# A change to a kernel

A Trainium2 kernel in raw Bass. Each change is traced through the code before it is run; then its result is given, and at the end why.

## The inputs

The reference program's inputs, by name, type and shape:

~~~text
L0_attn_x: float32 [2, 2048, 256]
L0_attn_Wq: float32 [256, 2048]
L0_attn_Wk: float32 [256, 2048]
L0_attn_Wv: float32 [256, 2048]
L0_attn_Wo: float32 [2048, 256]
L0_attn_betas: float32 [1, 16, 1, 128]
L0_ffn_gate_w: float32 [32, 256]
L0_ffn_gate_bias: float32 [32]
L0_ffn_w1: float32 [32, 256, 128]
L0_ffn_w2: float32 [32, 128, 256]
L0_ffn_w3: float32 [32, 256, 128]
L0_ffn_shared_gate: float32 [256, 256]
L0_ffn_shared_up: float32 [256, 256]
L0_ffn_shared_down: float32 [256, 256]
~~~

## The kernel

This version passes the check below. Parts that the changes do not touch are left out, as marked.

~~~python
import math
import concourse.bass as bass
from concourse import mybir
from contextlib import ExitStack
fp32 = mybir.dt.float32
fp32r = mybir.dt.float32r
u32 = mybir.dt.uint32
i32 = mybir.dt.int32
ALU = mybir.AluOpType
ACT = mybir.ActivationFunctionType
AX = mybir.AxisListType
B, S, D = 2, 2048, 256
H, DK = 16, 128
SEG = 64
BLK = 2 * SEG
NBLK = S // BLK
NC = D // 128
HG = 4
NG = H // HG
# ... lines 20 to 27 left out
CAP = 2 * (256 * TOPK // E)
# ... lines 29 to 44 left out
    def link(ins, alone=False):
# ... lines 46 to 51 left out
def layer(nc, ctx, io, scratch, out):
# ... lines 53 to 69 left out
    NT = NBLK * NG
# ... lines 71 to 88 left out
    with ExitStack() as first:
        w_hi, w_lo = (first.enter_context(nc.sbuf_tensor(name, [128, NG, 3, NC, HG * DK], fp32r))
                      for name in ("w_hi", "w_lo"))
    shared_place = sb("shared_place", [128, 2 * NG * 3 * NC * HG * DK])
    with ExitStack() as first:
        xt_hi, xt_lo = (first.enter_context(nc.sbuf_tensor(name, [128, NC, 2, BLK], fp32r))
                        for name in ("xt_hi", "xt_lo"))
        step_place = first.enter_context(nc.sbuf_tensor("step_place", [128, STEP_PLACE], fp32))
    expert_place = sb("expert_place", [128, STEP_PLACE + 2 * NC * 2 * BLK])
    w_land = shared_place[:, NG * 3 * NC * HG * DK:].rearrange(
        "p (g m c n) -> p g m c n", g=NG, m=3, c=NC)
# ... lines 100 to 115 left out
    first_picks = shared_place[:, NG * 3 * NC * HG * DK:NG * 3 * NC * HG * DK + PART]
    first_kept = shared_place[:, NG * 3 * NC * HG * DK + PART:NG * 3 * NC * HG * DK + PART + CAP]
# ... lines 118 to 207 left out
    names = ("w_hi_done w_lo_done bt_arrived bt_exp bt_ready bt_stored "
# ... lines 209 to 211 left out
             "q_mm k_mm v_mm s_mm kt_mm pt_mm numk_mm numq_mm upd_mm av_mm att_mm "
             "q_raw q_parts q_sig k_raw k_parts k_sig v_ready vb_ready vo_ready ksig_ready "
# ... lines 214 to 231 left out
    ROUNDS = CAP // 8
# ... lines 233 to 242 left out
    GATE_STEPS, PICK_STEP, STATS_STEPS, NEWTONS = 20, 15, 5, 3
    LN_STEPS = STATS_STEPS + 3 * NEWTONS
    def blocks(eng, body):
        for blk in range(NBLK):
# ... lines 247 to 249 left out
    def _(sp):
# ... lines 251 to 257 left out
        def load_betas(n):
            if n:
                sp.wait_ge(s["vb_ready"], 2 * n)
            g = n % NG
# ... lines 262 to 282 left out
        def load_picks():
            sp.wait_ge(s["pickv_stored"], 16 * B * (NBLK - 2))
            sp.wait_ge(s["v_mm"], 2 * (NT - NG + 1))
# ... lines 286 to 290 left out
        def body(blk, first, last):
            n = blk * NG
            if last:
                load_picks()
            load_betas(n + 1)
            if first:
                load_x(1)
                for g in range(2, NG):
# ... lines 299 to 315 left out
            if not first:
                store_columns(blk)
            if last:
                shared_loads()
            load_betas(n + 3)
            if not first:
                load_res(blk)
            if last:
                more_columns()
            if not last:
# ... lines 326 to 328 left out
            if not first:
                store_routing(blk)
                if not last:
# ... lines 332 to 389 left out
        def shared_loads():
            sp.wait_ge(s["v_mm"], 2 * (NT - NG + 2))
# ... lines 392 to 396 left out
        def more_columns():
            sp.wait_ge(s["v_mm"], 2 * (NT - NG + 3))
# ... lines 399 to 427 left out
        for k in range(NK):
            for b in range(B):
                sp.dma_start(yt[:, k * YB:(k + 1) * YB, b, :], y[:, k * YB:(k + 1) * YB, b, :]
                             ).then_inc(acc_arrived[k], 16)
        def store(lo, hi):
            for b in range(B):
                sp.dma_start(o[:, lo:hi, b, :], acc[:, lo:hi, b, :]).then_inc(s2["out_stored"], 16)
        for k in range(NK - 1):
            sp.wait_ge(s2["y_added"], k + 1)
            store(k * YB, (k + 1) * YB)
        sp.wait_ge(s2["y_added"], NK)
        store((NK - 1) * YB, NBLK - TG)
        for k in range(NBLK - TG, NBLK):
            sp.wait_ge(s2["acc_ready"], k + 1)
            store(k, k + 1)
        sp.wait_ge(s2["out_stored"], 16 * B * (NK + TG))
    @block.gpsimd
    def _(pool):
        nc.gpsimd.memset(ident[:, :], 0.0).then_inc(s["ident_ready"], 1)
        for i in range(2):
            nc.gpsimd.memset(by_piece[i][:, :], 0.0).then_inc(s["ident_ready"], 1)
        pool.wait_ge(s["ident_ready"], 3)
        nc.gpsimd.affine_select(out=ident[:, :], in_=ident[:, :], compare_op=ALU.not_equal,
                                fill=1.0, base=0, pattern=[[-1, 128]], channel_multiplier=1
                                ).then_inc(s["ident_ready"], 1)
        for i in range(2):
            nc.gpsimd.affine_select(out=by_piece[i][:, :], in_=by_piece[i][:, :],
                                    compare_op=ALU.not_equal, fill=1.0, base=-SEG * i,
                                    pattern=[[-SEG + 2 * SEG * i, 2], [-1, PIECES], [-PIECES, QR]],
                                    channel_multiplier=1).then_inc(s["ident_ready"], 1)
        nc.gpsimd.memset(mask[:, :], 0.0).then_inc(s["const_ready"], 1)
        pool.wait_ge(s["const_ready"], 1)
        for half in range(2):
            rows = ROWS[half]
            nc.gpsimd.affine_select(out=mask[rows, :], in_=mask[rows, :], compare_op=ALU.is_ge,
                                    fill=MASKED, base=0, pattern=[[-1, SEG]],
                                    channel_multiplier=1).then_inc(s["const_ready"], 1)
        pool.wait_ge(s["const_ready"], 3)
        for b in range(B):
            nc.gpsimd.iota(desc[b * E:(b + 1) * E, :], pattern=[[-1, BLK]], base=N - b * S,
                           channel_multiplier=0, allow_small_or_imprecise_dtypes=True
                           ).then_inc(s["desc_ready"], 1)
        def values_kept(n, seg):
            pool.wait_ge(s["v_ready"], 2 * n + seg + 1)
            pool.wait_ge(s["rows_arrived"], 16 * (n + 1))
            if n:
                pool.wait_ge(s["upd_mm"], 2 * (n - 1) + seg + 1)
            nc.gpsimd.tensor_tensor(dl[seg][:, :, 0:DK], val[:, seg, :, :], beta_rows[:, :, :],
# ... lines 476 to 482 stand in the diff
        pool.wait_ge(s["desc_ready"], B)
        nc.gpsimd.iota(junk[:, :], pattern=[[0, NB], [128, 2]], base=N, channel_multiplier=1,
                       allow_small_or_imprecise_dtypes=True).then_inc(s2["id_ready"], 1)
        nc.gpsimd.memset(first_half[:, :], 0.0).then_inc(s2["id_ready"], 1)
        pool.wait_ge(s2["id_ready"], 2)
        nc.gpsimd.memset(first_half[HALF[0], :], 1.0).then_inc(s2["id_ready"], 1)
        nc.gpsimd.iota(spare[:, :], pattern=[[1, CAP]], base=0, channel_multiplier=0,
                       allow_small_or_imprecise_dtypes=True).then_inc(s2["id_ready"], 1)
        pool.wait_ge(s2["id_ready"], 4)
        pool.wait_ge(s["zero_ready"], 2)
        for seg in range(2):
            values_kept(0, seg)
        for seg in range(2):
            values_attended(0, seg)
        def body(blk, first, last):
            for g in range(NG):
                n = blk * NG + g
                nxt = not (last and g == NG - 1)
                pool.wait_ge(s["s_max"], n + 1)
                nc.gpsimd.tensor_tensor(sm[:, :, :], sm[:, :, :],
                                        smx[:, :].unsqueeze(2).to_broadcast([128, T, SEG]),
                                        ALU.subtract).then_inc(s["s_shifted"], 1)
                pool.wait_ge(s["s_inv"], 2 * n + 2)
                nc.gpsimd.tensor_tensor(sm[:, :, :], sm[:, :, :],
                                        sinv[:, :].unsqueeze(2).to_broadcast([128, T, SEG]),
                                        ALU.mult).then_inc(s["p_ready"], 1)
                if nxt:
                    for seg in range(2):
                        values_kept(n + 1, seg)
                    for seg in range(2):
                        values_attended(n + 1, seg)
        blocks(pool, body)
        pool.wait_ge(s["gate_step"], GATE_STEPS * NBLK)
        last_rows = scratch["rows"][0:N, :].rearrange("(b n p) d -> n p b d", b=B, p=BLK)
        pool.dma_start(last_rows[NBLK - 1:NBLK].rearrange("n p b d -> p (n b) d"), xrow[:, :, :]
                       ).then_inc(s2["last_row_stored"], 16)
        pool.wait_ge(s["row_stored"], 16 * NBLK)
        pool.wait_ge(s2["last_row_stored"], 16)
        pool.wait_ge(s["zeroed"], 16 * (NBLK + 1))
        pool.wait_ge(s2["top_step"], 4 * ROUNDS + 3)
        pool.dma_start(scratch["toks"], idxf[:, 2, :]).then_inc(s2["toks_stored"], 16)
        def gather(p):
            if p >= RB:
                pool.wait_ge(s2["t_mm"], p - RB + 1)
                pool.wait_ge(s2["wc_ready"], (p - RB) // 2 + 1)
            pool.indirect_dma_start(
                out=rows_in[:, p % RB, :], out_offset=None, in_=scratch["rows"],
                in_offset=bass.IndirectOffsetOnAxis(ap=idx[:, p:p + 1], axis=0),
# ... lines 531 to 558 left out
    def _(act):
        act.dma_start(betas, io["betas"].rearrange("a h b d -> (a h b) d")
                      ).then_inc(s["bt_arrived"], 16)
        def split_hi(g, i):
            m = FIRST[i]
            act.wait_ge(w_arrived[m], 16 * (g + 1))
            nc.scalar.activation(w_hi[:, g, m, :, :].rearrange("p c n -> p (c n)"),
                                 w_land[:, g, m, :, :].rearrange("p c n -> p (c n)"), ACT.Copy
                                 ).then_inc(s["w_hi_done"], 1)
# ... lines 568 to 592 left out
        def values(n, seg):
            act.wait_ge(s["v_mm"], 2 * n + seg + 1)
            if n:
                act.wait_ge(s["vo_ready"], 2 * (n - 1) + seg + 1)
            nc.scalar.activation(val[:, seg, :, :].rearrange("p j d -> p (j d)"),
                                 seg_bank[seg][:, :], ACT.Copy).then_inc(s["v_ready"], 1)
# ... lines 599 to 603 left out
                                 bank_p[h][:, :], ACT.Copy).then_inc(s["ksig_ready"], 1)
        def read_out(n, seg):
            act.wait_ge(s["rdq_ready"], 2 * n + seg + 1)
            act.wait_ge(s["rdk_ready"], 4 * n + 2 * seg + (2 if 2 * n + seg + 1 < 2 * NT else 1))
            to = am[0][:, n % 2] if seg == 0 else am[1][:, 0]
            for j in range(HG):
                if j == H3 and 2 * n + seg + 1 < 2 * NT:
                    act.wait_ge(s["dl_ready"], 2 * n + seg + 1)
                t, at = chain(1, j)
                r = HG + (j + 1) % HG
                ins = nc.scalar.activation(to[:, j, :], t[:, at:at + DK], ACT.Copy,
                                           scale=rd[:, seg, r:r + 1])
            ins.then_inc(s["am_ready"], 1)
        def attended(n, g, blk):
            if blk is not None:
                act.wait_ge(s["wo_used"], PIECES // WC * blk)
            for seg in range(2):
                act.wait_ge(s["att_mm"], 2 * n + seg + 1)
                rows = att[:, :, :].rearrange("p a (s g m) -> p a s g m", s=2, m=HG * QR)
                nc.scalar.activation(
                    rows[:, :, seg, g, :], seg_bank[seg][:, :].rearrange("p (a m) -> p a m", m=HG * QR),
                    ACT.Copy).then_inc(s["att_ready"], 1)
        xt_hi_part(1)
        for i in range(3):
            split_hi(0, i)
        act.wait_ge(s["bt_arrived"], 16)
        nc.scalar.activation(bt[0], betas, ACT.Exp, scale=-1.0).then_inc(s["bt_exp"], 1)
        for h in range(2):
            keys(0, h)
        act.wait_ge(s["gwt_mm"], 1)
        nc.scalar.activation(gwt[:, :, :], bank_s[:, 0:NC * E], ACT.Copy
                             ).then_inc(s["gwt_ready"], 1)
        for seg in range(2):
            values(0, seg)
        for h in range(2):
            queries(0, h)
        for i in range(3):
            split_hi(1, i)
        for h in range(2):
            key_rows(0, h)
        def body(blk, first, last):
            for g in range(NG):
                n = blk * NG + g
                nxt = not (last and g == NG - 1)
                read_out(n, 0)
                if nxt:
                    for h in range(2):
                        keys(n + 1, h)
# ... lines 652 to 657 stand in the diff
                    attended(n - 1, (g - 1) % NG, None if first or g == 0 else blk)
# ... lines 659 to 664 stand in the diff
                    x_turn(blk + 2)
                read_out(n, 1)
                if nxt:
                    values(n + 1, 0)
                act.wait_ge(s["pt_mm"], n + 1)
                nc.scalar.activation(pt[:, :, :, :].rearrange("p j s q -> p (j s q)"),
# ... lines 671 to 679 stand in the diff
                    act.wait_ge(s["v_mm"], 2 * (n + 2))
                    xt_hi_part(blk + 2)
                if nxt:
                    for h in range(2):
                        key_rows(n + 1, h)
        def logits_exp(blk):
            act.wait_ge(s["lg_mm"], blk)
            nc.scalar.activation(eg[:, :, :], bank_a[:, 0:B * E], ACT.Exp, scale=-1.0
                                 ).then_inc(s["lg_exp"], 1)
        def side_x1t(blk):
            act.wait_ge(s["x1t_mm"], blk)
            nc.scalar.activation(turned[:, :], bank_v[:, :], ACT.Copy).then_inc(s["x1t_ready"], 1)
        def shared_silu(g, fc):
            act.wait_ge(s2["g_mm"], FC * g + fc + 1)
            if g:
                act.wait_ge(s2["sh_ready"], FC * (g - 1) + fc + 1)
            nc.scalar.activation(sil[:, fc, :], bank_g[fc][:, :], ACT.Silu
                                 ).then_inc(s2["sil_ready"], 1)
        blocks(act, body)
        attended(NT - 1, NG - 1, None)
        for part in (0, 2):
            ins = nc.scalar.activation(merge[:, :, part, CAP:128],
                                       ident[:, CAP:128].unsqueeze(1).to_broadcast([128, MB, CAP]),
                                       ACT.Copy)
        ins.then_inc(s2["ident_kept"], 1)
        shared_silu(0, 1)
        side_x1t(NBLK)
        logits_exp(NBLK)
        for g in range(1, FRONT):
            for fc in range(FC):
                shared_silu(g, fc)
        def columns(p):
            act.wait_ge(s2["t_mm"], p + 1)
            if p >= 2:
                act.wait_ge(s2["h_mm"], p - 1)
            nc.scalar.activation(rt[:, p % 2, :, :], bank_t[:, 0:NC * 128], ACT.Copy
                                 ).then_inc(s2["rt_ready"], 1)
        def silu(p):
            act.wait_ge(s2["h_mm"], p + 1)
            if p:
                act.wait_ge(s2["hh_ready"], p)
            nc.scalar.activation(hs[:, :], bank_h[p % 2][:, 0:F], ACT.Silu
                                 ).then_inc(s2["silu_ready"], 1)
        def hidden_columns(p):
            act.wait_ge(s2["ht_mm"], p + 1)
            if p:
                act.wait_ge(s2["y_mm"], p)
            nc.scalar.activation(ht[:, :], bank_ht[:, 0:128], ACT.Copy).then_inc(s2["ht_ready"], 1)
# ... lines 728 to 747 left out
    def _(dve):
        def split_lo(g, i):
            m = FIRST[i]
            dve.wait_ge(s["w_hi_done"], 3 * g + i + 1)
            nc.vector.tensor_tensor(w_lo[:, g, m, :, :].rearrange("p c n -> p (c n)"),
                                    w_land[:, g, m, :, :].rearrange("p c n -> p (c n)"),
                                    w_hi[:, g, m, :, :].rearrange("p c n -> p (c n)")
                                    .bitcast(fp32), ALU.subtract).then_inc(s["w_lo_done"], 1)
# ... lines 756 to 792 left out
            dve.wait_ge(s["xt_hi_ready"], count)
            nc.vector.tensor_tensor(xt_lo[:, :, :, :].rearrange("p c s t -> p (c s t)"),
                                    bank_v[:, :] if count == 1 else x_cols,
                                    xt_hi[:, :, :, :].rearrange("p c s t -> p (c s t)")
                                    .bitcast(fp32), ALU.subtract).then_inc(s["xt_lo_ready"], 1)
        def sigma_q(n, h):
            dve.wait_ge(s["q_parts"], 2 * (2 * n + h + 1))
            t = sigq[:, n % 2, HB * h:HB * h + HB, :, :, :].rearrange("p j s b t -> p (j s b t)")
            nc.vector.scalar_tensor_tensor(out=t, in0=t, scalar=1.0, in1=bank_p[h][:, :],
                                           op0=ALU.min, op1=ALU.add).then_inc(s["q_sig"], 1)
        def sigma_k(n, h):
            dve.wait_ge(s["k_parts"], 2 * (2 * n + h + 1))
            t = sigk[:, n % 2, HB * h:HB * h + HB, :, :, :].rearrange("p j s b t -> p (j s b t)")
            nc.vector.scalar_tensor_tensor(out=t, in0=t, scalar=1.0, in1=bank_p[h][:, :],
                                           op0=ALU.min, op1=ALU.add).then_inc(s["k_sig"], 1)
        def delta(n, seg, more=True):
            dve.wait_ge(s["numk_mm"], 2 * n + seg + 1)
            if more:
                nc.vector.reciprocal(rd[:, seg, 0:H3], chain_k[:, DK:DK + (H3 - 1) * ZC + 1:ZC]
                                     ).then_inc(s["rdk_ready"], 1)
            nc.vector.reciprocal(rd[:, seg, H3:H3 + 2], chain_3[:, DK:DK + ZC + 1:ZC]
                                 ).then_inc(s["rdk_ready"], 1)
            dve.wait_ge(s["numq_mm"], 2 * n + seg + 1)
            nc.vector.reciprocal(rd[:, seg, H3 + 2:2 * HG], chain_q[:, DK:DK + (H3 - 1) * ZC + 1:ZC]
                                 ).then_inc(s["rdq_ready"], 1)
            if not more:
                return
            dve.wait_ge(s["rdk_ready"], 4 * n + 2 * seg + 2)
            dve.wait_ge(s["vb_ready"], 2 * n + seg + 1)
            dve.wait_ge(s["vo_ready"], 2 * n + seg + 1)
            for j in range(HG):
                t, at = chain(0, j)
                ins = nc.vector.scalar_tensor_tensor(
                    out=dl[seg][:, j, 0:DK], in0=t[:, at:at + DK], scalar=rd[:, seg, j:j + 1],
                    in1=dl[seg][:, j, 0:DK], op0=ALU.mult, op1=ALU.subtract)
            ins.then_inc(s["dl_ready"], 1)
        def state_last(n, g, seg):
            dve.wait_ge(s["upd_mm"], 2 * n + seg + 1)
            for b in range(B):
                m = mem[:, HG * g + H3, b, :]
                ins = nc.vector.tensor_tensor(m, m, change(b, H3), ALU.subtract)
            ins.then_inc(s["mem3_ready"], 1)
        def state(n, g, seg):
            dve.wait_ge(s["upd_mm"], 2 * n + seg + 1)
            for b in range(B):
                m = mem[:, HG * g:HG * g + H3, b, :]
                ins = nc.vector.tensor_tensor(
                    m, m, (chain_k, chain_q)[b][:, 0:H3 * ZC].rearrange("p (j z) -> p j z", j=H3),
# ... lines 841 to 848 stand in the diff
                                        ).then_inc(s["att_summed"], 1)
        def residual(blk):
            dve.wait_ge(s["wo_used"], PIECES // WC * blk)
            dve.wait_ge(s["x1_stored"], 16 * blk)
            dve.wait_ge(s["xres_arrived"], 16 * blk)
            nc.vector.tensor_tensor(x1.rearrange("p b d -> p (b d)"), bank_v[:, :], turned[:, :],
                                    ALU.add).then_inc(s["x1_ready"], 1)
        def x1_stats(blk):
            dve.wait_ge(s["x1_ready"], blk)
            norm_stats(ln_x1, x1, "ln2_step", (blk - 1) * LN_STEPS)
        def x1_newton(blk, first_round, rounds):
            norm_newton(ln_x1, rounds, "ln2_step",
                        (blk - 1) * LN_STEPS + STATS_STEPS + 3 * first_round)
        def x1_apply(blk):
            dve.wait_ge(s["row_stored"], 16 * blk)
            norm_apply(ln_x1, xrow, x1, "x1_normed")
        def gate_link(blk, before):
            return link_on(dve, s["gate_step"], (blk - 1) * GATE_STEPS + before, s["dve_noted"])
        def gate_scores(blk):
            dve.wait_ge(s["lg_exp"], blk)
            link, v = gate_link(blk, 0), nc.vector
            link(v.tensor_scalar_add(eg[:, :, :], eg[:, :, :], 1.0))
            link(v.reciprocal(score[:, :, :], eg[:, :, :]))
            link(v.tensor_tensor(scb[:, :, :], score[:, :, :], gbias[:, :, :], ALU.add), True)
        def gate_group_sums(blk):
            link, v = gate_link(blk, 3), nc.vector
            for b in range(B):
                for i in range(GR):
                    ins = v.max(g8[:, b, i, :], scb[:, b, GE * i:GE * i + GE])
            link(ins)
            link(v.tensor_tensor(gsx[:, :, 0:GR], g8[:, :, :, 0], g8[:, :, :, 1], ALU.add), True)
        def gate_groups(blk):
            link, v = gate_link(blk, 5), nc.vector
            for b in range(B):
                ins = v.max(gtop[:, b, :], gsx[:, b, :])
            link(ins)
            link(v.tensor_copy(glist[:, :, 0:2], gtop[:, :, 0:2]), True)
            for b in range(B):
                ins = v.match_replace(out=grp[:, b, :], in_to_replace=glist[:, b, :],
                                      in_values=gsx[:, b, :], imm_value=BIG)
            link(ins)
            link(v.tensor_scalar(gm[:, :, :], grp[:, :, 0:GR], BIG, None, ALU.is_equal))
        def gate_best(blk):
            link, v = gate_link(blk, 9), nc.vector
            link(v.tensor_tensor(tmpa[:, :, :].rearrange("p b (g e) -> p b g e", g=GR),
# ... lines 894 to 899 stand in the diff
            link(v.tensor_copy(tlist[:, :, 0:TOPK], ttop[:, :, 0:TOPK]), True)
        def gate_picks(blk):
            link, v = gate_link(blk, 13), nc.vector
            for b in range(B):
                ins = v.match_replace(out=trp[:, b, :], in_to_replace=tlist[:, b, :],
                                      in_values=tmpx[:, b, :], imm_value=BIG)
            link(ins)
            link(v.tensor_scalar(pick[:, :, :], trp[:, :, 0:E], BIG, None, ALU.is_equal))
        def gate_weights(blk):
            link, v = gate_link(blk, PICK_STEP), nc.vector
            link(v.tensor_tensor(wsel[:, :, :], score[:, :, :], pick[:, :, :], ALU.mult))
            link(v.tensor_reduce(wsum[:, 0, :], wsel[:, :, :], axis=AX.X, op=ALU.add))
            link(v.tensor_scalar_add(wsum[:, 1, :], wsum[:, 0, :], 1e-20))
            link(v.reciprocal(wsum[:, 2, :], wsum[:, 1, :]))
            for b in range(B):
                ins = v.tensor_scalar(xrow[:, b, D:ROW], wsel[:, b, :], wsum[:, 2, b:b + 1], 2.0,
                                      ALU.mult, ALU.mult)
            link(ins)
        def picks(blk):
            dve.wait_ge(s["pickt_mm"], blk)
            dve.wait_ge(s["desc_ready"], B + blk - 1)
            if blk >= NBLK - 1:
                to = mid[:, 4 * CAP:] if blk < NBLK else last_picks[:, CAP:]
                for b in range(B):
                    e = slice(b * E, (b + 1) * E)
                    ins = nc.vector.tensor_tensor(to[:, b * BLK:(b + 1) * BLK], bank_a[e, 0:BLK],
                                                  desc[e, :], ALU.mult)
                ins.then_inc(s["pickv_ready"], 1)
            else:
                dve.wait_ge(s["pickv_stored"], 16 * B * (blk - 1))
                nc.vector.tensor_tensor(pickv, bank_a[0:B * E, 0:BLK],
                                        desc[:, :], ALU.mult).then_inc(s["pickv_ready"], 1)
            if blk < NBLK:
                dve.wait_ge(s["pickv_ready"], blk + 1)
                nc.vector.tensor_scalar_add(desc[:, :], desc[:, :], -float(BLK)
                                            ).then_inc(s["desc_ready"], 1)
        def first_earliest(k):
            dve.wait_ge(s["list_step"], k) if k else dve.wait_ge(s["picks_arrived"], 16 * 4)
            kept = first_kept[:, k // 2 * 8:k // 2 * 8 + 8]
            ins = (nc.vector.max(kept, first_picks) if k % 2 == 0 else
                   nc.vector.match_replace(out=first_picks, in_to_replace=kept,
                                           in_values=first_picks, imm_value=-1.0))
            ins.then_inc(s["list_step"], 1)
        done_rounds = [0]
        def earliest(count):
            for _ in range(count):
                first_earliest(done_rounds[0])
                done_rounds[0] += 1
# ... lines 948 to 951 left out
        x_newton(1, 0, NEWTONS)
        x_apply()
        xt_lo_part(1)
        for i in range(3):
            split_lo(0, i)
        dve.wait_ge(s["bt_exp"], 1)
        link = link_on(dve, s["bt_ready"], 0)
        link(nc.vector.tensor_scalar_add(bt[0], bt[0], 1.0))
        nc.vector.reciprocal(bt[1], bt[0]).then_inc(s["bt_ready"], 1)
        nc.vector.memset(mem[:, :, :, 0:DK], 0.0)
        nc.vector.memset(mem[:, :, :, DK:ZC], 1.0 / DK)
        for seg in range(2):
            nc.vector.memset(dl[seg][:, :, DK:ZC], -1.0)
        nc.vector.memset(gsx[:, :, :], SENT)
        nc.vector.memset(glist[:, :, :], SENT)
        nc.vector.memset(tmpx[:, :, :], SENT)
        nc.vector.memset(tlist[:, :, :], SENT).then_inc(s["zero_ready"], 1)
        dve.wait_ge(s["zero_ready"], 2)
        for h in range(2):
            sigma_k(0, h)
        for h in range(2):
            sigma_q(0, h)
        for i in range(3):
            split_lo(1, i)
        def shared_mul(g, fc):
            dve.wait_ge(s2["sil_ready"], FC * g + fc + 1)
            dve.wait_ge(s2["u_mm"], FC * g + fc + 1)
            if g:
                dve.wait_ge(s2["d_mm"], TG * g)
            nc.vector.tensor_tensor(sh[:, fc, :], sil[:, fc, :], bank_u[fc][:, :], ALU.mult
                                    ).then_inc(s2["sh_ready"], 1)
        def shared_add(g, k):
            dve.wait_ge(s2["d_mm"], TG * g + k + 1)
            a = acc[:, TG * g + k, :, :].rearrange("p b d -> p (b d)")
            nc.vector.tensor_tensor(a, a, bank_d[k][:, :], ALU.add).then_inc(s2["acc_ready"], 1)
        link = link_on(dve, s2["top_step"], 0)
        def top8(out, values, r):
            link(nc.vector.max(out[:, 8 * r:8 * r + 8], values))
            link(nc.vector.match_replace(out=values, in_to_replace=out[:, 8 * r:8 * r + 8],
                                         in_values=values, imm_value=-1.0))
        dve.wait_ge(s["const_ready"], 3)
        dve.wait_ge(s["bt_stored"], 32)
        def body(blk, first, last):
            for g in range(NG):
                n = blk * NG + g
                nxt = not (last and g == NG - 1)
                if n:
                    attended(n - 1)
                delta(n, 0)
                dve.wait_ge(s["s_mm"], n + 1)
                if n:
                    dve.wait_ge(s["pt_mm"], n)
                nc.vector.tensor_tensor(
                    sm[:, :, :], bank_s[:, :].rearrange("p (t c) -> p t c", t=T),
                    mask[:, :].unsqueeze(1).to_broadcast([128, T, SEG]), ALU.add
                    ).then_inc(s["s_masked"], 1)
# ... lines 1008 to 1015 stand in the diff
                state(n, g, 0)
                dve.wait_ge(s["s_exp"], n + 1)
                nc.vector.tensor_reduce(ssum[:, :], sm[:, :, :], axis=AX.X, op=ALU.add
# ... lines 1019 to 1056 stand in the diff
                    state_last(n, g, 1)
# ... lines 1058 to 1064 stand in the diff
                                        first_kept[q * E:(q + 1) * E, :])
        ins.then_inc(s["lists_kept"], 1)
        shared_mul(0, 0)
        dve.wait_ge(s["pickv_ready"], NBLK)
        dve.wait_ge(s["lists_kept"], 1)
        for r in range(ROUNDS):
            top8(last_picks, mid, r)
        residual(NBLK)
        x1_stats(NBLK)
        x1_newton(NBLK, 0, NEWTONS)
        x1_apply(NBLK)
        shared_mul(0, 1)
        gate_scores(NBLK)
# ... lines 1078 to 1083 stand in the diff
        shared_mul(1, 0)
        dve.wait_ge(s["pickv_ready"], NBLK + 1)
        for k in range(NK - 1):
            dve.wait_ge(acc_arrived[k], 16)
        for r in range(ROUNDS):
            top8(sel, last_picks, r)
            if r < 2:
                shared_add(0, r)
            if r == 2:
                shared_mul(1, 1)
            if r == 6:
                shared_mul(2, 0)
        dve.wait_ge(s2["id_ready"], 4)
        link(nc.vector.scalar_tensor_tensor(out=idxf[:, 0, :], in0=sel[:, :], scalar=0.0,
                                            in1=spare[:, :], op0=ALU.is_equal, op1=ALU.mult))
        link(nc.vector.scalar_tensor_tensor(out=idxf[:, 1, :], in0=sel[:, :], scalar=-1.0,
                                            in1=idxf[:, 0, :], op0=ALU.mult, op1=ALU.add))
        link(nc.vector.tensor_scalar_add(idxf[:, 2, :], idxf[:, 1, :], float(N)))
        dve.wait_ge(s2["sel_mm"], 1)
        nc.vector.tensor_copy(idx[:, :], bank_t[:, 0:NP]).then_inc(s2["idx_ready"], 1)
        nc.vector.tensor_copy(tokf[:, :], bank_t[:, 0:NP]).then_inc(s2["idx_ready"], 1)
        shared_mul(2, 1)
        for k in range(TG):
            shared_add(1, k)
        shared_mul(3, 0)
        for k in range(TG):
            shared_add(2, k)
        shared_mul(3, 1)
        def weights(q):
            for k in range(2):
                dve.wait_ge(gathered[2 * q + k], 16)
            flat = rows_in[:, :, :].rearrange("p k d -> p (k d)")
            for h in range(2):
                at = 2 * q % RB * ROW + D + 4 * q + h
                ins = nc.vector.tensor_copy(wc[HALF[h], 2 * q:2 * q + 2],
                                            flat[HALF[h], at:at + ROW + 3:ROW + 2])
            ins.then_inc(s2["wc_ready"], 1)
        def hidden(p):
            dve.wait_ge(s2["silu_ready"], p + 1)
            if p:
                dve.wait_ge(s2["ht_mm"], p)
            nc.vector.tensor_tensor(hh[:, :], hs[:, :], bank_h[p % 2][:, F:2 * F], ALU.mult
                                    ).then_inc(s2["hh_ready"], 1)
        def scaled(p):
            dve.wait_ge(s2["y_mm"], p + 1)
            dve.wait_ge(s2["wc_ready"], p // 2 + 1)
            if p >= 4:
                dve.wait_ge(s2["m_mm"], 2 * (p // 2) - 2)
# ... lines 1132 to 1203 left out
    def _(pe):
# ... lines 1205 to 1236 left out
                    for seg in range(2):
                        c = (j * B + b) * SEG
                        ins = mm(bank_s[ROWS[seg], c:c + SEG], qraw[:, j, seg, b, :],
                                 kraw[:, j, seg, b, :], start=True, stop=True)
            ins.then_inc(s["s_mm"], 1)
        def key_transposes(n, h):
            pe.wait_ge(s["q_sig"], 2 * n + h + 1)
            for j in range(HB):
                for seg in range(2):
                    c = (j * 2 + seg) * DK
                    ins = nc.tensor.transpose(
                        bank_p[h][:, c:c + DK],
                        sigk[:, n % 2, HB * h + j, seg, :, :].rearrange("p b t -> p (b t)"),
                        ident[:, :])
            ins.then_inc(s["kt_mm"], 1)
        def numerators(n, g, seg):
            if n or seg:
                pe.wait_ge(s["mem_ready"], 2 * n + seg)
            if seg == 0:
                pe.wait_ge(s["k_sig"], 2 * n + 2)
                pe.wait_ge(s["q_sig"], 2 * n + 2)
            def head(kind, j):
                sig = (sigk, sigq)[kind][:, n % 2]
                t, at = chain(kind, j)
                for b in range(B):
                    half = b if seg == 0 or kind == 0 else 1 - b
                    ins = mm(t[ROWS[half], at:at + ZC], sig[:, j, seg, b, :],
                             mem[:, HG * g + j, b, :], start=True, stop=True)
                return ins
            for j in range(HG):
                head(0, j)
            head(1, H3).then_inc(s["numk_mm"], 1)
            for j in range(H3):
                ins = head(1, j)
            ins.then_inc(s["numq_mm"], 1)
        def update(n, seg):
            pe.wait_ge(s["dl_ready"], 2 * n + seg + 1)
            pe.wait_ge(s["am_ready"], 2 * n + seg + 1)
            if seg == 0:
                pe.wait_ge(s["s_masked"], n + 1)
            else:
                pe.wait_ge(s["pt_ready"], n + 1)
            for j in range(HG):
                for b in range(B):
                    ins = mm(change(b, j), ksig[ROWS[b], j, seg, :], dl[seg][ROWS[b], j, :],
                             start=True, stop=True)
            ins.then_inc(s["upd_mm"], 1)
        def attend(n, more):
# ... lines 1285 to 1301 stand in the diff
                out = seg_bank[seg][:, :].rearrange("p (b a j q) -> p b a j q", b=B, j=HG, q=QR)
                t = am[0][:, n % 2] if seg == 0 else am[1][:, 0]
                for j in range(HG):
                    ins = nc.tensor.transpose(out[:, :, :, j, :], t[:, j, :], by_piece[seg][:, :])
                ins.then_inc(s["att_mm"], 1)
        def probability_transposes(n):
            pe.wait_ge(s["p_ready"], n + 1)
            for j in range(HG):
                ins = nc.tensor.transpose(
                    bank_s[:, j * BLK:(j + 1) * BLK],
                    sm[:, j * B:j * B + B, :].rearrange("p b t -> p (b t)"), ident[:, :])
            ins.then_inc(s["pt_mm"], 1)
        def project_out(blk, n):
            pe.wait_ge(s["att_ready"], 2 * n)
            for i in range(PIECES):
                if i % WC == 0:
                    pe.wait_ge(wo_arrived[i % WR // WC], 16 * ((PIECES * (blk - 1) + i) // WR + 1))
                for b in range(B):
                    ins = mm(bank_v[:, b * D:(b + 1) * D], att[:, b * PIECES + i, :],
                             wo[:, i % WR, :], start=(i == 0 and b == 0), stop=(i == PIECES - 1),
                             skip_group_check=True)
                if i % WC == WC - 1:
                    ins.then_inc(s["wo_used"], 1)
        def x1_transposes(blk):
            pe.wait_ge(s["x1_normed"], blk)
            for c in range(NC):
                for b in range(B):
                    ins = nc.tensor.transpose(bank_v[:, (c * B + b) * BLK:(c * B + b + 1) * BLK],
                                              xrow[:, b, c * 128:(c + 1) * 128], ident[:, :])
            ins.then_inc(s["x1t_mm"], 1)
        def logits(blk):
            pe.wait_ge(s["x1t_ready"], blk)
            for b in range(B):
                for c in range(NC):
                    ins = mm(bank_a[:, b * E:(b + 1) * E], x1t[:, c, b, :], gwt[:, c, :],
                             start=c == 0, stop=c == NC - 1)
            ins.then_inc(s["lg_mm"], 1)
        def pick_transposes(blk):
            pe.wait_ge(s["gate_step"], GATE_STEPS * (blk - 1) + PICK_STEP)
            nc.tensor.transpose(bank_a[0:B * E, 0:BLK], pick[:, :, :].rearrange("p b e -> p (b e)"),
                                ident[:, :]).then_inc(s["pickt_mm"], 1)
        pe.wait_ge(s["ident_ready"], 6)
        pe.wait_ge(s["x_normed"], 1)
        x_transposes()
        pe.wait_ge(s["gw_arrived"], 16)
        for c in range(NC):
            ins = nc.tensor.transpose(bank_s[:, c * E:(c + 1) * E], gw[:, c * 128:(c + 1) * 128],
                                      ident[0:E, 0:E])
# ... lines 1350 to 1355 left out
        for seg in range(2):
# ... lines 1357 to 1391 left out
        def pair_tokens():
            pe.wait_ge(s2["top_step"], 4 * ROUNDS + 3)
# ... lines 1394 to 1444 left out
        def body(blk, first, last):
            for g in range(NG):
                n = blk * NG + g
                gn = (g + 1) % NG
                nxt = not (last and g == NG - 1)
                numerators(n, g, 0)
                if nxt:
                    if g == NG - 1:
                        pe.wait_ge(s["xt_lo_ready"], blk + 2)
                    if first and g + 1 < NG:
# ... lines 1455 to 1475 left out
                if g == 0 and not first:
                    project_out(blk, n)
                if g == 1 and not first:
                    x1_transposes(blk)
                if g == 2 and not last:
# ... lines 1481 to 1485 left out
                if nxt:
                    if g == 0 and not first:
                        pe.wait_ge(s["x1_ready"], blk)
                    if g == 1 and not first:
                        pe.wait_ge(s["x1t_ready"], blk)
                    if g == 2 and not last:
# ... lines 1492 to 1495 left out
                if nxt and not first and g % 2:
                    pe.wait_ge(s["v_ready"], 2 * (n + 1) + 1)
                if g == 1 and not first:
                    logits(blk)
                if g == 3 and not first:
# ... lines 1501 to 1503 left out
                if g == 1 and not first:
                    pe.wait_ge(s["lg_exp"], blk)
                if g == 3 and not first:
# ... lines 1507 to 1589 left out
~~~

## The check

Each version is built for the chip and then run in the instruction-level simulator with its race detector on. The run must end, and the outputs must be finite and agree with the reference within bounds. A version can fail by a data race, a semaphore race, a deadlock, NaN or inf, wrong values, a read of memory that it has not written, or a refusal by the build. The simulator fills memory that was never written with NaN and refuses most reads of bytes that still belong to an earlier tile.

## Change 1, to the kernel above

~~~diff
--- before.py
+++ after.py
@@ -476,7 +476,7 @@
                                     ALU.mult).then_inc(s["vb_ready"], 1)
         def values_attended(n, seg):
             if n:
-                pool.wait_ge(s["av_mm"], 2 * (n - 1) + seg + 1)
+                pool.wait_ge(s["av_mm"], n)
             pool.wait_ge(s["vb_ready"], 2 * n + seg + 1)
             nc.gpsimd.tensor_tensor(vo[:, seg, :, :], val[:, seg, :, :], dl[seg][:, :, 0:DK],
                                     ALU.subtract).then_inc(s["vo_ready"], 1)
@@ -652,6 +652,8 @@
                 act.wait_ge(s["s_shifted"], n + 1)
                 nc.scalar.activation(sm[:, :, :], sm[:, :, :], ACT.Exp, scale=KSCALE
                                      ).then_inc(s["s_exp"], 1)
+                if first and g + 2 < NG:
+                    split_hi(g + 2, 0)
                 if not nxt:
                     shared_silu(0, 0)
                 if n:
@@ -659,6 +661,9 @@
                 if nxt:
                     for h in range(2):
                         queries(n + 1, h)
+                if first and g + 2 < NG:
+                    split_hi(g + 2, 1)
+                    split_hi(g + 2, 2)
                 if g == 1 and not first:
                     side_x1t(blk)
                 if g == 2 and not last:
@@ -671,9 +676,6 @@
                                      bank_s[:, :], ACT.Copy).then_inc(s["pt_ready"], 1)
                 if nxt:
                     values(n + 1, 1)
-                if first and g + 2 < NG:
-                    for i in range(3):
-                        split_hi(g + 2, i)
                 if g == 1 and not first:
                     logits_exp(blk)
                 if g == 2 and not last:
@@ -841,8 +843,8 @@
                     ALU.subtract)
             ins.then_inc(s["mem_ready"], 1)
         def attended(n):
+            dve.wait_ge(s["av_mm"], n + 1)
             for seg in range(2):
-                dve.wait_ge(s["av_mm"], 2 * n + seg + 1)
                 dve.wait_ge(s["am_ready"], 2 * n + seg + 1)
                 t = (am[0][:, n % 2] if seg == 0 else am[1][:, 0]).rearrange("p j d -> p (j d)")
                 nc.vector.tensor_tensor(t, t, seg_bank[seg][:, :], ALU.add
@@ -894,6 +896,8 @@
                                  scb[:, :, :].rearrange("p b (g e) -> p b g e", g=GR),
                                  gm[:, :, :].unsqueeze(3).to_broadcast([128, B, GR, GE]), ALU.mult))
             link(v.tensor_scalar_add(tmpx[:, :, 0:E], tmpa[:, :, :], 0.0), True)
+        def gate_top(blk):
+            link, v = gate_link(blk, 11), nc.vector
             for b in range(B):
                 ins = v.max(ttop[:, b, :], tmpx[:, b, 0:E])
             link(ins)
@@ -1008,8 +1012,20 @@
                 dve.wait_ge(s["s_masked"], n + 1)
                 nc.vector.tensor_reduce(smx[:, :], sm[:, :, :], axis=AX.X, op=ALU.max
                                         ).then_inc(s["s_max"], 1)
+                if g == 1 and not first:
+                    x1_newton(blk, 1, 1)
+                if g == 3 and not first:
+                    gate_best(blk)
                 if nxt:
                     sigma_k(n + 1, 0)
+                if g == 1 and not first:
+                    x1_newton(blk, 2, 1)
+                if g == 2 and not first:
+                    gate_scores(blk)
+                if g == 3 and not first:
+                    gate_top(blk)
+                if last:
+                    earliest((1, 1, 0, 0)[g])
                 state_last(n, g, 0)
                 if nxt:
                     sigma_k(n + 1, 1)
@@ -1019,38 +1035,39 @@
                                         ).then_inc(s["s_inv"], 1)
                 dve.wait_ge(s["s_inv"], 2 * n + 1)
                 nc.vector.reciprocal(sinv[:, :], ssum[:, :]).then_inc(s["s_inv"], 1)
+                if first and g + 2 < NG:
+                    split_lo(g + 2, 0)
                 if g == 0 and not last:
                     x_stats(blk + 2)
+                if g == 1 and not first:
+                    x1_apply(blk)
                 if g == 2 and not first:
-                    gate_scores(blk)
+                    gate_group_sums(blk)
                 if g == 3 and not first:
                     gate_picks(blk)
                 if last:
-                    earliest((0, 1, 2, 2)[g])
+                    earliest((1, 0, 0, 0)[g])
                 delta(n, 1, nxt)
                 if nxt:
                     for h in range(2):
                         sigma_q(n + 1, h)
                 if first and g + 2 < NG:
-                    for i in range(3):
-                        split_lo(g + 2, i)
+                    split_lo(g + 2, 1)
+                    split_lo(g + 2, 2)
                 if g == 0 and not first:
                     residual(blk)
                     x1_stats(blk)
-                    x1_newton(blk, 0, NEWTONS)
-                    x1_apply(blk)
+                    x1_newton(blk, 0, 1)
                 if g == 1 and not last:
                     x_newton(blk + 2, 0, NEWTONS)
                     x_apply()
                 if g == 2 and not first:
-                    gate_group_sums(blk)
                     gate_groups(blk)
-                    gate_best(blk)
                 if g == 3 and not first:
                     gate_weights(blk)
                     picks(blk)
                 if last:
-                    earliest((1, 3, 3, 3)[g])
+                    earliest((0, 2, 1, 0)[g])
                 if g == 2 and not last:
                     xt_lo_part(blk + 2)
                 if nxt:
@@ -1058,7 +1075,7 @@
                     state(n, g, 1)
         blocks(dve, body)
         attended(NT - 1)
-        earliest(1)
+        earliest(2 * ROUNDS - 7)
         dve.wait_ge(s["list_step"], 2 * ROUNDS)
         for q in range(4):
             ins = nc.vector.tensor_copy(mid[:, q * CAP:(q + 1) * CAP],
@@ -1078,6 +1095,7 @@
         gate_group_sums(NBLK)
         gate_groups(NBLK)
         gate_best(NBLK)
+        gate_top(NBLK)
         gate_picks(NBLK)
         gate_weights(NBLK)
         picks(NBLK)
@@ -1285,17 +1303,17 @@
             pe.wait_ge(s["pt_ready"], n + 1)
             if not more:
                 pe.wait_ge(s["att_ready"], 2 * n)
-            for seg in range(2):
-                pe.wait_ge(s["vo_ready"], 2 * n + seg + 1)
-                if more:
-                    pe.wait_ge(s["v_ready"], 2 * (n + 1) + seg + 1)
-                for j in range(HG):
+            pe.wait_ge(s["vo_ready"], 2 * n + 2)
+            if more:
+                pe.wait_ge(s["v_ready"], 2 * (n + 1) + 2)
+            for j in range(HG):
+                for seg in range(2):
                     for b in range(B):
                         half = b if seg == 0 else 1 - b
                         ins = mm(seg_bank[seg][ROWS[half], j * DK:(j + 1) * DK],
                                  pt[ROWS[b], j, seg, :], vo[ROWS[b], seg, j, :],
                                  start=True, stop=True)
-                ins.then_inc(s["av_mm"], 1)
+            ins.then_inc(s["av_mm"], 1)
         def attended_transposes(n):
             for seg in range(2):
                 pe.wait_ge(s["att_summed"], 2 * n + seg + 1)
~~~

### Trace

1. The hunks in order.
   - Pool `values_attended`: the wait on `av_mm` becomes `n`; it guards `vo[:, seg]`.
   - ACT body: `split_hi(g + 2, 0)` moves to after `s_exp`, and parts 1 and 2 to after `queries`; the old triple goes. Touches `w_hi`, `w_land`, `w_hi_done`.
   - DVE `attended`: one wait `av_mm >= n + 1` replaces one per segment. Touches `am`, `seg_bank`.
   - `gate_best` is cut in two; `gate_top` starts at link count 11. Touches `tmpx`, `ttop`, `tlist`, `gate_step`.
   - DVE body: `x1_newton`, `x1_apply`, the gate parts, `split_lo` and `earliest` are placed elsewhere. Touches `ln2_step`, `gate_step`, `w_lo_done`, `list_step`.
   - DVE tail: `earliest(1)` becomes `earliest(2 * ROUNDS - 7)`; `gate_top(NBLK)` is added.
   - PE `attend`: heads outside, segments inside, one `av_mm` increment per n.

2. `av_mm` counts. The new `attend(n)` increments once, so after `attend(n)` the value is n+1. DVE `attended(n)` waits n+1: for n=0 it waits 1, for n=63 (NT = 16·4 = 64) it waits 64. Pool `values_attended(n)` waits n, meaning `attend(n-1)` is done, before overwriting `vo` that it read. Since the skill says matmuls complete in program order, the increment on the last matmul covers both segments. The counts agree in all printed waits.

3. Does `attend` close a cycle by waiting for both segments first? It needs `vo_ready >= 2n+2` and `v_ready >= 2n+4`. The `vo_ready` pair for n needs `av_mm >= n`, an earlier round. `values(n + 1, 1)` on ACT needs `v_mm` and `vo_ready >= 2n+2`, neither of which needs `attend(n)`. For the last n, `more` is false and only `vo_ready` and the `att_ready` wait remain. No cycle shows here.

4. PSUM in `attend`. Segment 0 sends row half b to output half b of `seg_bank[0]`; segment 1 sends b to output half 1-b of `seg_bank[1]`. For each bank and quadrant the row half is constant, so the new interleaving never puts two row tiles on one bank and quadrant. Every matmul has `start=True, stop=True`, so no open group can lose its written bits. DVE reads the banks only after the single increment. This closes.

5. Weight splits. In block 0 at g=0, ACT emits `split_hi(2,0)`, then (2,1), (2,2); at g=1 the same for group 3. Increments stay in order, so `3 * g + i + 1` still names the right part: group 2 gives 7, 8, 9. DVE waits 7 after `s_inv`; ACT issues that part straight after `s_exp`, which DVE already had to await. Parts 1 and 2 come after `queries` on ACT and after `sigma_q` on DVE. `w_land` is the half of `shared_place` that `w_lo` occupied, so the subtraction is in place element for element. The loads that raise `w_arrived` are in left-out lines.

6. Gate chain. `gate_scores` begins at 0 with 3 links, sums at 3 with 2, groups at 5 with 4, `gate_best` at 9 with 2 links, `gate_top` at 11 with 2 links, picks at 13 with 2, weights at 15 with 5, reaching 20 = `GATE_STEPS`. In the body the order is scores, sums, groups in g=2, then best, top, picks, weights in g=3. In the tail `gate_top(NBLK)` sits between best and picks. The chain is intact.

7. `x1_newton`. Rounds (0,1) in g=0, (1,1) and (2,1) in g=1; bases are 5, 8, 11 past `(blk - 1) * LN_STEPS`, and LN_STEPS = 5+9 = 14. `x1_apply` follows after `s_inv` in g=1. PE issues `x1_transposes(blk)` in g=1 waiting `x1_normed`. Whether PE work that DVE needs before `x1_apply`, such as `update(n, 0)`, precedes that wait stands in left-out lines, so this remains open and carries no finding.

8. `earliest`. Each call of `first_earliest` adds 1 to `list_step`. How many calls are there, and how many are wanted? After the body `dve.wait_ge(s["list_step"], 2 * ROUNDS)` stands unchanged, with `ROUNDS = CAP // 8`. CAP follows from `ident[:, CAP:128].unsqueeze(1).to_broadcast([128, MB, CAP])`: the width 128-CAP must equal CAP, so CAP = 64, ROUNDS = 8 and the wait is for 16.
   The old calls: (0,1,2,2) gives 5, (1,3,3,3) gives 10, the tail 1; total 16. This matches the wait exactly, which also shows that no other call is hidden: a seventeenth would slice `first_kept` at 64, past its 64 columns.

9. The new calls in the last block, by g:
   - after `s_max`: (1,1,0,0), 2 calls;
   - after `s_inv`: (1,0,0,0), 1 call;
   - at the end: (0,2,1,0), 3 calls.

   Running totals are 2 after g=0, 5 after g=1, 6 after g=2, 6 after g=3. The tail adds 2·8-7 = 9, so `done_rounds` ends at 15. The calls made are k = 0 to 14; k = 15, the final `match_replace`, is never issued. `list_step` therefore stops at 15. With six calls in the body, seven is the wrong number to subtract.

10. Can anything else raise `list_step`? The only printed increment is `ins.then_inc(s["list_step"], 1)` in `first_earliest`, on DVE itself, and the exact old total leaves no place for another. Instructions queued after the wait cannot pass it, since the wait is on DVE's own stream. So DVE stops before the copies into `mid`, `lists_kept` never rises, and `residual(NBLK)`, `top_step` and `acc_ready` never advance. Pool then waits on `gate_step >= GATE_STEPS * NBLK` for ever.

11. Early start of `earliest`. The first call now sits after `s_max` of the last block's g=0 and waits `picks_arrived >= 64`. SP runs `load_picks()` first in that block, on `pickv_stored` for earlier blocks and `v_mm >= 2 * (NT - NG + 1)`, the values of n=60, projected during n=59. These do not need the waiting DVE instruction. This one closes.

12. Weighing. The `av_mm` rewrite, splits and gate chain close on printed lines; the place of the PE `x1_normed` wait is open but would also end as a hang. The `list_step` shortfall, 15 against 16, is certain on every schedule. The forecast is a hang of the vector engine just after the block loop, with the other engines waiting behind it.

Verdict before the run: it deadlocks (chance of passing: 3 in 100).

### Result

The version deadlocked.

~~~text
DeadlockException: Deadlock detected!
simulate(): machine quiescent with 47 timeline(s) still parked — deadlock:
  core 0 I-11637: parked on SemWait { wait: SyncWait { sync_type: semaphore, id: 172, ant_name: Some("list_step"), wait_mode: sem_ge_imm, wait_value: Some(16), wait_reg: None }, receive_overhead_ns: 7 }
  core 0 I-1957: parked on SemWait { wait: SyncWait { sync_type: semaphore, id: 176, ant_name: Some("gate_step"), wait_mode: sem_ge_imm, wait_value: Some(320), wait_reg: None }, receive_overhead_ns: 8 }
  core 0 I-25130: parked on SemWait { wait: SyncWait { sync_type: semaphore, id: 160, ant_name: Some("x1_normed"), wait_mode: sem_ge_imm, wait_value: Some(16), wait_reg: None }, receive_overhead_ns: 29 }
[cut]
~~~

## Trying a fix

Steps 8 to 10 found this: I-11637 waits for `list_step` 16, while six body calls and nine tail calls give 15. I-1957 (`gate_step` 320) and I-25130 (`x1_normed` 16) follow from it. The tail must make ten calls; changing it keeps the new body placement. The message is cut.

~~~diff
--- before.py
+++ after.py
@@ -1076,5 +1076,5 @@
         blocks(dve, body)
         attended(NT - 1)
-        earliest(2 * ROUNDS - 7)
+        earliest(2 * ROUNDS - 6)
         dve.wait_ge(s["list_step"], 2 * ROUNDS)
         for q in range(4):
~~~

Six calls in the last block and ten in the tail make sixteen, so the last `match_replace` is issued and the wait for 16 passes. The column slice for k = 15 ends at 64, within `first_kept`. The parked waits name only work behind the block loop, so the moved body parts did finish. The remaining risk is a second fault in the tail or in left-out lines that the hang hid. Chance of passing: 88 in 100.

The patched version passed the check.

The run confirms the count: ten tail calls bring `list_step` to 16, and no second fault showed. This cures the fault on the vector engine, though the patched version was not run on a chip. It gives up no part of the change. "The tail must make ten calls" holds only while the body makes six; one more call in a tuple such as `(0, 2, 1, 0)`, with the tail line as it stood, would also make sixteen.

## Why change 1 failed

The rule comes from the code: the increments that can happen while a wait is still unmet must bring the semaphore to the awaited value. Here every increment and the wait stand in one engine's stream, so only the increments queued before the wait count. Before the change, tuples and tail that summed exactly to `2 * ROUNDS` protected these lines. A chip would hang as well (not run); the Trainium skill's page on debugging hangs lists an unsatisfiable semaphore wait as a cause.

The trace in hindsight. The forecast of a deadlock was right. Steps 8 and 9 decided it, and step 10 rightly put the stop on the vector engine; the `gate_step` wait that it named was found parked.

Step 3 is false in "only `vo_ready` and the `att_ready` wait remain": `pe.wait_ge(s["pt_ready"], n + 1)` remains too, three waits in all. The verdict is untouched.

Steps 3, 5, 7 and 11 leaned partly on left-out lines, namely the tensor engine's order and the loads. The doubt in step 7 over `x1_normed` is settled: the patched version keeps that placement of `x1_apply(blk)` and passed.

To carry over. When calls that each raise a semaphore are redistributed over loop trips and a tail, add up every tuple and the tail, and compare the sum with the unchanged wait.
